# A change to a kernel

A Trainium2 kernel in Tile for eight cores. Each change is traced through the code before it is run; then its result is given, and at the end why.

## The inputs

From the reference program:

~~~python
kernel_name = 'mk_macaron_d1_jaxref_r8_82418e'
~~~

The reference program's inputs, by name, type and shape, before any split over the cores:

~~~text
L0_attn_u: bfloat16 [1, 2048, 256]
L0_attn_W_in: bfloat16 [1160, 256]
L0_attn_conv_w: bfloat16 [640, 4]
L0_attn_conv_b: bfloat16 [640]
L0_attn_dt_bias: bfloat16 [8]
L0_attn_A_log: bfloat16 [8]
L0_attn_D_param: bfloat16 [8]
L0_attn_norm_w: bfloat16 [512]
L0_attn_W_out: bfloat16 [256, 512]
L0_ffn_W_q: bfloat16 [256, 128]
L0_ffn_keys: bfloat16 [2, 64, 64]
L0_ffn_down_embed: bfloat16 [512, 256]
L0_ffn_up_embed: bfloat16 [512, 256]
L0_ffn_gate_w: bfloat16 [256, 1024]
L0_ffn_up_w: bfloat16 [256, 1024]
L0_ffn_down_w: bfloat16 [1024, 256]
~~~

## The kernel

This version passes the check below. Parts that the changes do not touch are left out, as marked.

~~~python
import ml_dtypes
import numpy as np
from concourse import mybir
import concourse.bass as bass
from concourse.libnrt import (
    PhysicalAddress,
    get_dma_mask_from_physical,
    logical_to_physical_core_id,
)
BF = mybir.dt.bfloat16
F32 = mybir.dt.float32
ACT = mybir.ActivationFunctionType
ALU = mybir.AluOpType
ENG = mybir.EngineType
GROUPS = [list(range(8))]
NEG = -1.0e30
def input_shard_spec():
    return {}
def _mask_table():
    tab = np.zeros((8, 18), np.float32)
    for c in range(8):
        tab[c, 16 + c // 4] = 1.0
        tab[c, 0:c] = 1.0
        tab[c, 8 + c : 16] = 1.0
    return tab
def _const_table():
    t = np.zeros((128, 400), np.float32)
    i = np.arange(128)
    t[:, 0:128] = np.eye(128)
    t[:, 128:256] = i[:, None] <= i[None, :]
    for b in range(3):
        for k in range(16):
            t[32 * b + k, 384 + k] = 1.0
    return t.astype(ml_dtypes.bfloat16)
# ... lines 35 to 48 left out
class K:
    def __init__(self, tc, ins, out, sb, pp):
        self.tc, self.nc, self.ins, self.out = tc, tc.nc, ins, out
        self.sb, self.pp = sb, pp
    def ps(self, name, dtype=F32):
        return self.pp.tile([128, 512 if dtype == F32 else 1024], dtype, tag="ps", name=name)
    def warm(self, n):
        for _ in range(n):
            self.nc.tensor.matmul(self.wps[:], self.zero[:, 0:128], self.zero[:], start=True, stop=True)
    def t(self, shape, dtype, name):
        return self.sb.tile(list(shape), dtype, name=name)
    def load(self):
        nc, ins, t = self.nc, self.ins, self.t
        u = ins["L0_attn_u"][0]
        win = ins["L0_attn_W_in"]
        ca = nc.inline_tensor(_const_table(), name="ctab")
        self.cA = t([128, 400], BF, "cA")
        self.winT = t([128, 2, 640], BF, "winT")
# ... lines 67 to 70 left out
        self.keys = t([128, 2, 64], BF, "keys")
        self.wq = t([128, 2, 128], BF, "wq")
# ... lines 73 to 81 left out
        self.cb = t([1, 640], BF, "cb")
        self.dtb = t([1, 8], BF, "dtb")
        self.alog = t([128, 8], BF, "alog")
        self.dpar = t([128, 8], BF, "dpar")
        self.mtab = t([128, 18], F32, "mtab")
        self.c3 = t([128, 2, 128], BF, "c3")
        self.ntab = t([128, 16, 64], BF, "ntab")
        a, s, g = nc.scalar, nc.sync, nc.gpsimd
        pid = s.partition_id()
        s.dma_start(out=self.xq[:], in_=u.rearrange("(s r) d -> r s d", s=2)[bass.ds(pid * 128, 128), :, :])
        s.dma_start(out=self.x[:], in_=u[bass.ds(pid * 256, 256), :].rearrange("(t p) d -> p t d", p=128))
        a.dma_start(out=self.cA[:], in_=ca[:, :])
        a.dma_start(out=self.cwn[:], in_=ins["L0_attn_conv_w"].rearrange("(b p) k -> p b k", p=128))
        a.dma_start(out=self.wq[:], in_=ins["L0_ffn_W_q"].rearrange("(k p) j -> p k j", p=128))
        for h in range(2):
            g.dma_start(out=self.keys[64 * h : 64 * h + 64], in_=ins["L0_ffn_keys"].rearrange("t d k -> d t k"))
        for k in range(2):
            s.dma_start_transpose(out=self.winT[:, k : k + 1, :], in_=win[512:1152, k * 128 : (k + 1) * 128])
        cols = lambda name, i: ins[name][:, i * 512 : (i + 1) * 512].rearrange("(k p) j -> p k j", p=128)
        for i in range(2):
            s.dma_start(out=self.gw[i][:], in_=cols("L0_ffn_gate_w", i))
            s.dma_start(out=self.uw[i][:], in_=cols("L0_ffn_up_w", i))
            if i == 0:
                s.dma_start(out=self.wdn[:], in_=win[1152:1160, :])
                s.dma_start(out=self.alog[:], in_=ins["L0_attn_A_log"][:].unsqueeze(0).broadcast_to((128, 8)))
        for k in range(2):
            s.dma_start_transpose(out=self.deT[:, k : k + 1, :], in_=ins["L0_ffn_down_embed"][:, k * 128 : (k + 1) * 128])
        s.dma_start(out=self.dw[:], in_=ins["L0_ffn_down_w"].rearrange("(k p) j -> p k j", p=128))
        s.dma_start(out=self.ue[:], in_=ins["L0_ffn_up_embed"].rearrange("(k p) j -> p k j", p=128))
        for k in range(2):
            s.dma_start_transpose(out=self.wzT[:, k : k + 1, :], in_=win[0:512, k * 128 : (k + 1) * 128])
        s.dma_start_transpose(out=self.woT[:], in_=ins["L0_attn_W_out"][:, :])
        bc = lambda name: ins[name][:].unsqueeze(0)
        s.dma_start(out=self.dtb[:], in_=bc("L0_attn_dt_bias"))
        tab = nc.inline_tensor(_mask_table(), name="mtab_d")
        s.dma_start(out=self.mtab[:], in_=tab[bass.ds(pid, 1), :].broadcast_to((128, 18)))
        s.dma_start(out=self.nw[:], in_=ins["L0_attn_norm_w"].rearrange("(k p) -> p k", p=128))
        s.dma_start(out=self.dpar[:], in_=bc("L0_attn_D_param").broadcast_to((128, 8)))
        s.dma_start(out=self.cb[:], in_=bc("L0_attn_conv_b"))
        ct = nc.inline_tensor(_decay_table(), name="ctab2")
        s.dma_start(out=self.c3[:].rearrange("p a b -> p (a b)"), in_=ct[:, 0:256])
        s.dma_start(out=self.ntab[:].rearrange("p a b -> p (a b)"), in_=ct[:, 256:1280])
        self.ident = self.cA[:, 0:128]
        self.sel = self.cA[0:96, 384:400]
    def taps_mm(self, b):
        p = self.ps("cw")
        pv = p[:].rearrange("p (a c) -> p a c", a=4)
        for tap in range(4):
            self.nc.tensor.matmul(pv[:, tap, :], self.cwn[:, b, tap : tap + 1].broadcast_to((128, 128)), self.ident, start=True, stop=True)
        return pv
    def taps_ev(self, b, pv, eng):
        eng(self.cwb[:, :, b * 128 : (b + 1) * 128], pv)
    def conv_weight(self, eng, k, tap):
        eng.tensor_tensor(self.wconv[:, k, tap, :], self.winT[:, k, :], self.cwb[:, tap, :], ALU.mult)
    def stats(self, src, st, mv, i):
        self.nc.vector.bn_stats(st[:, i, :], src)
        self.nc.vector.bn_aggr(mv[:, i, :], st[:, i, :])
    def rstd(self, dst, src, scale=1.0):
        a = self.nc.scalar
        a.activation(dst, src, ACT.Ln, scale=scale, bias=self.eps[:])
        a.activation(dst, dst, ACT.Exp, scale=-0.5)
    def norm(self, src, mv, rs, xn, i):
        self.nc.vector.tensor_scalar(xn[:, i, :], src, mv[:, i, 0:1], rs[:, i : i + 1], ALU.subtract, ALU.mult)
    def transpose_tile(self, pv, xn_i, t):
        for k in range(2):
            self.nc.tensor.transpose(pv[:, k, t, :], xn_i[:, k * 128 : (k + 1) * 128], self.ident)
    def gate_mm(self, xT, c2):
        nc = self.nc
        pg, pu = self.ps("pg"), self.ps("pu")
        gv, uv = (p[:].rearrange("p (a l) -> p a l", a=2) for p in (pg, pu))
        for w, v in ((self.gw, gv), (self.uw, uv)):
            for a in range(2):
                ch = c2 * 2 + a
                for k in range(2):
                    nc.tensor.matmul(v[:, a, :], w[ch // 4][:, k, (ch % 4) * 128 : (ch % 4 + 1) * 128], xT[:, k, :], start=k == 0, stop=k == 1)
        return gv, uv
    def gate_act(self, gv, nm):
        sg = self.sb.tile([128, 2, 256], BF, tag=nm + "sg", bufs=4, name="sg")
        self.nc.scalar.activation(sg[:], gv, ACT.Silu)
        return sg
    def gate_mul(self, sg, uv, hT, c2):
        self.nc.vector.tensor_tensor(hT[:, c2 * 2 : c2 * 2 + 2, :], sg[:], uv, ALU.mult)
    def gate_mul_pool(self, sg, uv, hT, c2):
        u = self.sb.tile([128, 2, 256], BF, tag="ucopy", bufs=2, name="ucopy")
        self.nc.scalar.copy(u[:], uv)
        self.nc.gpsimd.tensor_tensor(hT[:, c2 * 2 : c2 * 2 + 2, :], sg[:], u[:], ALU.mult)
    def gate_chunk(self, xT, c2, hT, nm):
        gv, uv = self.gate_mm(xT, c2)
        sg = self.gate_act(gv, nm)
        self.gate_mul(sg, uv, hT, c2)
    def dots(self, xT, sd, c2):
        nc = self.nc
        p = self.ps("dots")
        pv = p[:].rearrange("p (a l) -> p a l", a=2)
        for a in range(2):
            ch = c2 * 2 + a
            for k in range(2):
                nc.tensor.matmul(pv[:, a, :], self.deT[:, k, ch * 128 : (ch + 1) * 128], xT[:, k, :], start=k == 0, stop=k == 1)
        nc.scalar.activation(sd[:, c2 * 2 : c2 * 2 + 2, :], pv, ACT.Silu)
    def key_weights(self):
        nc = self.nc
        p = self.ps("wqT", BF)
        for k in range(2):
            nc.tensor.transpose(p[:, k * 128 : (k + 1) * 128], self.wq[:, k, :], self.ident)
        nc.vector.tensor_copy(self.wqT[:].rearrange("p k f -> p (k f)"), p[:, 0:256])
        w = [self.ps(f"wk{e}") for e in range(2)]
        for k in range(2):
            for e in range(2):
                nc.tensor.matmul(w[e][:, k * 128 : (k + 1) * 128], self.wqT[64 * e : 64 * e + 64, k, :], self.keys[64 * e : 64 * e + 64].rearrange("p s k -> p (s k)"), start=True, stop=True)
        return w
    def route_scores(self, rv, RM, nm):
        v = self.nc.vector
        m8 = self.t([128, 2, 2, 8], F32, f"{nm}m8")
        for x in range(2):
            for y in range(2):
                v.max(m8[:, x, y, :], rv[:, x, y, :])
        top = m8[:, :, :, 0:1]
        v.tensor_tensor(RM[:, :, :, 8:72], rv, top.broadcast_to((128, 2, 2, 64)), ALU.subtract)
        v.tensor_tensor(RM[:, :, :, 0:8], m8[:], top.broadcast_to((128, 2, 2, 8)), ALU.subtract)
    def outer(self, eng, dst, A, c0, n, e, op):
        eng.tensor_tensor(dst, A[:, 0, e, c0 : c0 + 8].unsqueeze(2).broadcast_to((128, 8, n)), A[:, 1, e, c0 : c0 + n].unsqueeze(1).broadcast_to((128, 8, n)), op)
    def route_exp(self, RM, nm):
        XE = self.t([128, 2, 2, 72], F32, f"{nm}XE")
        self.nc.scalar.activation(XE[:].rearrange("p a b c -> p (a b c)"), RM[:].rearrange("p a b c -> p (a b c)"), ACT.Exp)
        return XE
    def route_top(self, XE, nm):
        nc, t, v, g = self.nc, self.t, self.nc.vector, self.nc.gpsimd
        E = t([128, 2, 8, 64], F32, f"{nm}E")
        cE = t([128, 2, 8, 8], F32, f"{nm}cE")
        top = t([128, 2, 8], F32, f"{nm}top")
        z = t([128, 2], F32, f"{nm}z")
        rz = t([128, 2], F32, f"{nm}rz")
        dg = t([128, 2, 128], BF, f"{nm}dg")
        for e in (1, 0):
            self.outer(g, E[:, e], XE, 8, 64, e, ALU.mult)
        v.tensor_tensor(cE[:], XE[:, 0, :, 0:8].unsqueeze(3).broadcast_to((128, 2, 8, 8)), XE[:, 1, :, 0:8].unsqueeze(2).broadcast_to((128, 2, 8, 8)), ALU.mult)
        for e in range(2):
            v.max(top[:, e, :], cE[:, e].rearrange("p a b -> p (a b)"))
        v.tensor_reduce(z[:], top[:], mybir.AxisListType.X, ALU.add)
        v.reciprocal(rz[:], z[:])
        P = t([128, 2, 512], BF, f"{nm}P")
        acc = t([128, 2], F32, f"{nm}acc")
        return E, top, z, dg, P, acc, rz
    def route_dg(self, r, fn):
        for e in (1, 0):
            fn(r[3][:, e], r[6][:, e : e + 1])
    def route_p(self, r, e):
        v = self.nc.vector
        E, top, z, dg, P, acc, rz = r
        Ef = E[:, e].rearrange("p a b -> p (a b)")[:, 0:511]
        v.scalar_tensor_tensor(P[:, e, 0:511], Ef, top[:, e, 7:8], Ef, ALU.is_ge, ALU.mult, accum_out=acc[:, e : e + 1])
        v.tensor_tensor(P[:, e, 511:512], z[:, e : e + 1], acc[:, e : e + 1], ALU.subtract)
    def apply_mm(self, P, dg):
        p = self.ps("pT")
        pv = p[:].rearrange("p (c l) -> p c l", c=4)
        for ch in range(4):
            self.nc.tensor.matmul(pv[:, ch, :], P[:, ch * 128 : (ch + 1) * 128], dg, start=True, stop=True)
        return pv
    def apply_mul(self, pv, sd, hT, e, tt):
        sl = slice(tt * 64, tt * 64 + 64)
        sdv = sd[:].rearrange("p c (l two) -> p c l two", two=2)
        hv = hT[:, 8:12, :].rearrange("p c (l two) -> p c l two", two=2)
        self.nc.vector.tensor_tensor(hv[:, :, sl, e], sdv[:, :, sl, e], pv[:, :, sl], ALU.mult)
    def ffn_tail(self, hT, sd, r, steps, fin, fill=lambda: None):
        TT = (1, 0)
        P, dg = r[4], r[3]
        po = {tt: self.ps(f"po{tt}") for tt in TT}
        pv = {}
        for s in steps:
            if callable(s):
                s()
            elif s[0] == "P":
                self.route_p(r, s[1])
            elif s[0] == "T":
                pv[s[1]] = self.apply_mm(P[:, s[1]], dg[:, s[1]])
            else:
                for tt in TT:
                    self.down(po[tt], hT, tt, *s)
        for tt in TT:
            for e in (1, 0):
                self.apply_mul(pv[e], sd, hT, e, tt)
            self.down(po[tt], hT, tt, 8, 12)
        fill()
        for tt in TT:
            fin(tt, po[tt])
    def down(self, po, hT, t, c0, c1):
        for ch in range(c0, c1):
            w = self.dw[:, ch, :] if ch < 8 else self.ue[:, ch - 8, :]
            self.nc.tensor.matmul(po[:, 0:256], hT[:, ch, t * 128 : (t + 1) * 128], w, start=ch == 0, stop=ch == 11)
    def gather(self, dst, src, **kw):
        tc = self.tc
        with tc.collective(replica_groups=GROUPS, shared_outs=[dst], sems=1) as cc:
            (s,) = cc.sems
            inc = cc.remote_dma_broadcast_einops(dst, src, remote_sem=s, **kw)
            cc.wait_inc(s, inc, acquire=[dst])
    def phys(self, arm, r):
        return logical_to_physical_core_id(arm.logical - arm.logical % 8 + r, arm.node_id_4)
    def send(self, cc, arm, r, dst, src, sem):
        pa = PhysicalAddress.from_phys(self.phys(arm, r), node_id=arm.node_id_4)
        mask = get_dma_mask_from_physical(arm.pa.phys, pa.phys)
        cc.remote_dma(dst, src, remote_sem=sem, pid=pa.pnc, routing_id=pa.rid, dma_engine_mask=mask)
    def incs(self, arm, srcs, r):
        return sum(bin(get_dma_mask_from_physical(self.phys(arm, s), self.phys(arm, r))).count("1") for s in srcs)
    def prep(self):
# ... lines 286 to 288 left out
        self.ones_r = t([1, 128], BF, "ones_r")
        self.ones_f = t([128, 128], F32, "ones_f")
        self.upper = t([128, 128], F32, "upper")
        self.wqT = t([128, 2, 128], BF, "wqT")
        self.Wp = t([128, 2, 2, 2, 64], BF, "Wp")
        self.Wsel = t([128, 4, 64], BF, "Wsel")
        self.Ws2 = t([128, 4, 64], BF, "Ws2")
        self.ones_w = t([1, 256], BF, "ones_w")
        self.selp = t([96, 2, 4, 2, 64], BF, "selp")
        self.wconv = t([128, 2, 4, 640], BF, "wconv")
        self.wdtT = t([128, 2, 8], BF, "wdtT")
        self.aneg = t([128, 8], F32, "aneg")
# ... lines 301 to 304 left out
        self.FIN = t([128, 2, 7, 256], BF, "FIN")
        a.preload_act_table_set("natural_log_exp_and_others")
        self.zero = t([128, 512], BF, "zero")
        self.wps = self.pp.tile([128, 512], F32, tag="warm", bufs=1, name="warm")
        v.memset(self.zero[:], 0.0)
        self.warm(5)
        nc.sync.dma_start(out=self.FIN[:].rearrange("p a b c -> p (a b) c"), in_=self.zero[:, 0:256].unsqueeze(1).broadcast_to((128, 14, 256)))
        v.memset(self.ones_r[:], 1.0)
        v.memset(self.ones_w[:], 1.0)
        v.memset(self.ones_f[:], 1.0)
        v.memset(self.H1[:, 0, :], 0.0)
        v.memset(self.eps[:], 1e-5)
        for sp in self.sp:
            v.memset(sp[:], 1.0)
    def run(self):
        tc, nc, t = self.tc, self.nc, self.t
        v, g, a, T = nc.vector, nc.gpsimd, nc.scalar, nc.tensor
        TT = (1, 0)
        self.load()
        self.prep()
        st = t([128, 4, 6], F32, "f1st")
        mv = t([128, 4, 2], F32, "f1mv")
        rs = t([128, 4], F32, "f1rs")
        xn = t([128, 4, 256], BF, "f1xn")
        xT = t([128, 2, 256], BF, "xT1")
        xqT = t([128, 2, 256], BF, "xqT")
        src = [self.x[:, 0, :], self.x[:, 1, :], self.xq[:, 0, :], self.xq[:, 1, :]]
        def feat(i0):
            p = self.ps("tp", BF)
            pv = p[:, 0:512].rearrange("p (k t l) -> p k t l", k=2, t=2)
            for j in range(2):
                self.norm(src[i0 + j], mv, rs, xn, i0 + j)
                self.transpose_tile(pv, xn[:, i0 + j, :], j)
            return p
        cw = [self.taps_mm(b) for b in range(5)]
        self.taps_ev(0, cw[0], v.tensor_copy)
        for b in (1, 2, 3):
            self.taps_ev(b, cw[b], a.copy)
        for i in (2, 3):
            self.stats(src[i], st, mv, i)
        self.rstd(rs[:, 2:4], mv[:, 2:4, 1])
        self.taps_ev(4, cw[4], a.copy)
        for i in (0, 1):
            self.stats(src[i], st, mv, i)
        wk = self.key_weights()
        self.rstd(rs[:, 0:2], mv[:, 0:2, 1])
        for e in range(2):
            a.copy(self.Wp[:, e].rearrange("p k s c -> p (k s c)"), wk[e][:, 0:256])
        for k, tap in ((0, 3), (1, 3), (0, 2)):
            self.conv_weight(g, k, tap)
        self.warm(2)
        fq = feat(2)
        self.warm(1)
        fx = feat(0)
        self.warm(1)
        flat = lambda ap: ap.rearrange("p k l -> p (k l)")
        a.copy(flat(xqT[:]), fq[:, 0:512])
        v.tensor_copy(flat(xT[:]), fx[:, 0:512])
        self.vpid = v.partition_id()
        a.activation(self.aneg[:], self.alog[:], ACT.Exp)
        hT = t([128, 12, 256], BF, "f1hT")
        sd = t([128, 4, 256], BF, "f1sd")
        rp = self.ps("r")
        rv = rp[:, 0:256].rearrange("p (s e k) -> p s e k", s=2, e=2)
        for s in range(2):
            for k in range(2):
                T.matmul(rv[:, s], xqT[:, k, s * 128 : (s + 1) * 128], self.Wp[:, :, k, s, :], start=k == 0, stop=k == 1)
        RM = t([128, 2, 2, 72], F32, "f1RM")
        self.route_scores(rv, RM, "f1")
        gu = [self.gate_mm(xT, 0)]
        XE = self.route_exp(RM, "f1")
        a.preload_act_table_set("silu_and_others")
        self.conv_weight(v, 1, 2)
        r = self.route_top(XE, "f1")
        self.route_dg(r, lambda o, z: g.tensor_scalar(o, self.ident, z, None, ALU.mult))
        pd_ = self.ps("pwd", BF)
        for k in range(2):
            T.transpose(pd_[:, k * 8 : k * 8 + 8], self.wdn[:, k * 128 : (k + 1) * 128], self.ident[0:8, 0:8])
        mul = lambda i: (lambda: self.gate_mul(sg[i], gu[i][1], hT, i))
        steps = [("P", 1), mul(0), ("P", 0), (0, 2), mul(1), mul(2), ("T", 1), ("T", 0), (2, 4), (4, 6), (6, 8)]
        for i in (1, 2):
            gu.append(self.gate_mm(xT, i))
        sg = [self.gate_act(gu[i][0], "f1") for i in range(3)]
        gu.append(self.gate_mm(xT, 3))
        sg.append(self.gate_act(gu[3][0], "f1"))
        self.gate_mul_pool(sg[3], gu[3][1], hT, 3)
        self.dots(xT, sd, 0)
        self.dots(xT, sd, 1)
        a.preload_act_table_set("natural_log_exp_and_others")
        for k, tap in ((0, 1), (1, 1), (0, 0)):
            self.conv_weight(g, k, tap)
        g.tensor_copy(self.upper[:], self.cA[:, 128:256])
        g.tensor_copy(self.selp[:], self.sel.rearrange("p (t j h) -> p t h j", t=2, j=2).unsqueeze(4).broadcast_to((96, 2, 4, 2, 64)))
        a.copy(self.nwf[:], self.nw[:])
        Wv = self.Wp[:].rearrange("p e k s c -> p (e k) s c")
        a.activation(self.Wsel[:], Wv[:, :, 0, :], ACT.Copy, scale=self.mtab[:, 16:17])
        a.activation(self.Ws2[:], Wv[:, :, 1, :], ACT.Copy, scale=self.mtab[:, 17:18])
        g.tensor_tensor(self.Wsel[:], self.Wsel[:], self.Ws2[:], ALU.add)
        for h in range(4):
            a.activation(self.woT[:, h, :], self.woT[:, h, :], ACT.Copy, scale=self.nwf[:, h : h + 1])
        v.tensor_copy(self.wdtT[:].rearrange("p k h -> p (k h)"), pd_[:, 0:16])
        v.tensor_scalar(self.aneg[:], self.aneg[:], -1.0, None, ALU.mult)
        x1 = t([128, 2, 256], F32, "x1")
        lnt = self.ln_alloc("m")
        def fin(tt, po):
            v.scalar_tensor_tensor(x1[:, tt, :], po[:, 0:256], 0.5, self.x[:, tt, :], ALU.mult, ALU.add)
        self.ffn_tail(hT, sd, r, steps, fin, lambda: self.conv_weight(v, 1, 0))
        self.ln_stats(x1, lnt)
        x2, lnt = self.mamba(x1, lnt)
        self.ffn2(x2, lnt)
    def ln_alloc(self, nm):
        t = self.t
        return t([128, 2, 6], F32, nm + "st"), t([128, 2, 2], F32, nm + "mv"), t([128, 2], F32, nm + "rs"), t([128, 2, 256], BF, nm + "xn")
    def ln_stats(self, x, lnt):
        st, mv, rs, xn = lnt
        for tt in (1, 0):
            self.nc.vector.bn_stats(st[:, tt, :], x[:, tt, :])
        for tt in (1, 0):
            self.nc.vector.bn_aggr(mv[:, tt, :], st[:, tt, :])
        self.rstd(rs[:], mv[:, :, 1])
    def ln_norm2(self, x, lnt):
        st, mv, rs, xn = lnt
        for tt in (1, 0):
            self.norm(x[:, tt, :], mv, rs, xn, tt)
        p = [self.ps("tp", BF)[:, 0:256].rearrange("p (k t l) -> p k t l", k=2, t=1) for _ in range(2)]
        for tt in (1, 0):
            self.transpose_tile(p[tt], xn[:, tt, :], 0)
        return [q[:, :, 0, :] for q in p]
    def mamba(self, x1, lnt):
        tc, nc, t = self.tc, self.nc, self.t
        v, g, a, T = nc.vector, nc.gpsimd, nc.scalar, nc.tensor
        TT = (1, 0)
        h3 = lambda ap: ap.rearrange("p (h d) -> p h d", h=8)
        b3 = lambda ap: ap.unsqueeze(2).broadcast_to((128, 8, 64))
        xm = t([128, 2, 260], BF, "xm")
        h1 = t([128, 2, 3], BF, "h1")
        H1 = self.H1
        xs = t([128, 2, 512], BF, "xs")
# ... lines 443 to 447 left out
        def conv_begin(tt):
            px[tt] = self.ps(f"px{tt}")
            T.matmul(px[tt][:], self.ones_r[:], self.cb[:, 0:512], start=True, stop=False)
        def taps_of(tt, taps):
            for tap in taps:
                for k in range(2):
                    yield k, tap, tap == 0 and k == 1, xm[:, k, 1 + tap + tt * 128 : 129 + tap + tt * 128]
        def conv(tt, taps):
            for k, tap, last, lw in taps_of(tt, taps):
                T.matmul(px[tt][:], lw, self.wconv[:, k, tap, 0:512], start=False, stop=last)
        def z_proj(tt):
            pz = self.ps("pz")
            for k in range(2):
                T.matmul(pz[:], xm[:, k, 4 + tt * 128 : 132 + tt * 128], self.wzT[:, k, :], start=k == 0, stop=k == 1)
            return pz
        conv_begin(1)
        conv_begin(0)
        self.warm(5)
        pd = self.ps("pd")
        dv = pd[:, 0:16].rearrange("p (t h) -> p t h", t=2)
        pc = pd[:, 32:64]
        a.preload_act_table_set("softplus")
        pk = self.ln_norm2(x1, lnt)
        v.tensor_copy(xm[:, :, 132:260], pk[1])
        v.tensor_copy(xm[:, :, 4:132], pk[0])
        v.tensor_copy(h1[:], pk[1][:, :, 125:128])
        self.gather(H1[:, 1:9, :], h1[:].rearrange("p k c -> p (k c)"), repeat="R p f -> S p R f")
        diag = lambda o, w, n: g.tensor_tensor(o, self.ident.unsqueeze(1).broadcast_to((128, n, 128)), w.unsqueeze(2).broadcast_to((128, n, 128)), ALU.mult)
        for j in range(2):
            diag(self.dgD[:, 4 * j : 4 * j + 4, :], self.dpar[:, 4 * j : 4 * j + 4], 4)
        for tt in TT:
            for k in range(2):
                T.matmul(dv[:, tt, :], xm[:, k, 4 + tt * 128 : 132 + tt * 128], self.wdtT[:, k, :], start=k == 0, stop=False)
            T.matmul(dv[:, tt, :], self.ones_r[:], self.dtb[:], start=False, stop=True)
            if tt:
                pz1 = z_proj(1)
        dt = t([128, 2, 8], F32, "dt")
        a.activation(dt[:], dv, ACT.Softplus)
        a.preload_act_table_set("natural_log_exp_and_others")
        aa = t([128, 2, 8], F32, "aa")
        v.tensor_tensor(aa[:], dt[:], self.aneg[:].unsqueeze(1).broadcast_to((128, 2, 8)), ALU.mult)
        conv(1, (3,))
        af = aa[:].rearrange("p t h -> p (t h)")
        T.matmul(pc[:, 0:16], self.upper[:], af, start=True, stop=True)
        T.matmul(pc[:, 16:32], self.ones_f[:], af, start=True, stop=True)
        conv(1, (2, 1, 0))
        pt = self.ps("pt")[0:16, 0:128]
        T.matmul(pt, af, self.upper[:], start=True, stop=True)
        cum = t([128, 8, 8], F32, "cum")
        v.tensor_copy(cum[:, 0:4].rearrange("p a b -> p (a b)"), pc)
        c3 = self.c3
        r1 = t([16, 128], F32, "r1")
        r2 = t([16, 128], F32, "r2")
        mid = t([16, 128], BF, "mid")
        e4 = t([128, 4], F32, "e4")
        d4 = t([128, 4], F32, "d4")
        dgX = t([128, 4, 128], BF, "dgX")
        v.tensor_tensor(cum[:, 7, :], cum[:, 2, :], cum[:, 3, :], ALU.add)
        v.tensor_tensor(cum[:, 5:7, :], cum[:, 3:1:-1, :], cum[:, 1::-1, :], ALU.subtract)
        v.tensor_tensor(cum[:, 4, :], cum[:, 7, :], cum[:, 0, :], ALU.subtract)
        wd = t([128, 6, 8], F32, "wd")
        we = wd[:, 2:6]
# ... lines 510 to 516 left out
        ET = t([128, 8, 4], F32, "ET")
# ... lines 518 to 521 left out
        both = lambda ap: ap.unsqueeze(1).broadcast_to((16, 2, 128))
# ... lines 523 to 525 left out
        v.tensor_copy(c3[32:48], both(mid[:]))
        v.tensor_tensor(r2[:], r1[:], mid[:], ALU.subtract)
        v.tensor_copy(c3[64:80], both(r2[:]))
        conv(0, (3, 2, 1, 0))
        pbT = self.ps("pbT")[:, 0:256]
        T.matmul(pbT, self.cb[:, 512:640], self.ones_w[:], start=True, stop=False)
        for tap in (3, 2, 1, 0):
            for k in range(2):
                T.matmul(pbT, self.wconv[:, k, tap, 512:640], xm[:, k, 1 + tap : 257 + tap], start=False, stop=tap == 0 and k == 1)
        pz0 = z_proj(0)
        def x_silu(tt):
            for j in range(2):
                a.activation(xs[:, tt, j * 256 : (j + 1) * 256], px[tt][:, j * 256 : (j + 1) * 256], ACT.Silu)
        x_silu(1)
        a.activation(zs[:, 1, :], pz1[:], ACT.Silu)
        x_silu(0)
        a.activation(bT[:], pbT[0:64], ACT.Silu)
        a.activation(cT[64:128], pbT[64:128], ACT.Silu)
        a.activation(cT[0:64], pbT[64:128], ACT.Silu)
        a.activation(zs[:, 0, :], pz0[:], ACT.Silu)
        a.preload_act_table_set("natural_log_exp_and_others")
        ptB = self.ps("ptB", BF)
        for tt in range(2):
            T.transpose(ptB[:, tt * 64 : (tt + 1) * 64], bT[:, tt * 128 : (tt + 1) * 128], self.ident[0:64, 0:64])
        xw = t([128, 3, 512], BF, "xw")
        xdt = t([128, 2, 512], BF, "xdt")
        g.tensor_tensor(h3(xdt[:, 1, :]), h3(xs[:, 1, :]), b3(dt[:, 1, :]), ALU.mult)
        g.tensor_tensor(h3(xdt[:, 0, :]), h3(xs[:, 0, :]), b3(dt[:, 0, :]), ALU.mult)
        sp = self.sp
        wx = t([128, 7, 4], F32, "wx")
        m7 = lambda o: self.mtab[:, o : o + 7].unsqueeze(2).broadcast_to((128, 7, 4))
        hh = lambda ap, j: ap[:, j * 256 : (j + 1) * 256].rearrange("p (h d) -> p h d", h=4)
        def xw_half(i, tt, j):
            v.tensor_tensor(hh(xw[:, i, :], j), hh(xs[:, tt, :], j), we[:, i, 4 * j : 4 * j + 4].unsqueeze(2).broadcast_to((128, 4, 64)), ALU.mult)
        xw_half(1, 1, 0)
        v.tensor_tensor(sp[0][:, 0:7], ET[:, 1:8], m7(1), ALU.mult)
        xw_half(1, 1, 1)
        v.tensor_tensor(sp[0][:, 0:7], sp[0][:, 0:7], m7(9), ALU.add)
        xw_half(0, 0, 0)
        v.tensor_tensor(sp[1][:, 0:7], sp[0][:, 0:7], sp[0][:, 1:8], ALU.mult)
        xw_half(0, 0, 1)
        v.tensor_tensor(sp[2][:, 0:7], sp[1][:, 0:7], sp[1][:, 2:9], ALU.mult)
        v.tensor_copy(bn[:].rearrange("p a b -> p (a b)"), ptB[:, 0:128])
        v.tensor_tensor(wx[:], sp[2][:, 0:7], sp[2][:, 4:11], ALU.mult)
        pS = self.ps("pS")
        for j in range(2):
# ... lines 572 to 576 left out
        ST = t([128, 8, 256], BF, "ST")
# ... lines 578 to 582 left out
        L = t([128, 2, 8, 128], BF, "L")
        c96 = c3[0:96, 0, :]
        def e_block(tt):
            p = self.ps("pE")
            pv = p[:].rearrange("p (h l) -> p h l", h=4)
            for h in range(4):
                T.matmul(pv[:, h, :], self.selp[:, tt, h].rearrange("p a b -> p (a b)"), c96, start=True, stop=True)
            a.activation(ecum[:, tt], pv, ACT.Exp)
        def d_block(tt, hh):
            p = self.ps("pD")
            pv = p[:].rearrange("p (h l) -> p h l", h=4)
            o = tt * 8 + hh * 4
            for b in range(2):
                T.matmul(pv[:, :, b * 64 : (b + 1) * 64], c3[:, b, :], self.ntab[:, o : o + 4, :], start=b == 0, stop=False)
            for h in range(4):
                T.matmul(pv[:, h, :], self.sel[:, o + h : o + h + 1].broadcast_to((96, 128)), c96, start=False, stop=h == 3)
            a.activation(L[:, tt, hh * 4 : hh * 4 + 4, :], pv, ACT.Exp)
        def ce_mul(tt, eng):
            eng.tensor_tensor(ce[:, tt], ecum[:, tt], cT[:, tt * 128 : (tt + 1) * 128].unsqueeze(1).broadcast_to((128, 4, 128)), ALU.mult)
        def l_mul(tt):
            v.tensor_tensor(L[:, tt], L[:, tt], cb[:, tt : tt + 1, :].broadcast_to((128, 8, 128)), ALU.mult)
        pys = {}
        def y_diag(tt):
            for j in range(2):
                py = pys[tt, j] = self.ps(f"py{tt}{j}")
                for h in range(4):
                    hd = 4 * j + h
                    T.matmul(py[:, h * 64 : (h + 1) * 64], self.dgD[:, hd, :], xs[:, tt, hd * 64 : (hd + 1) * 64], start=h == 0, stop=False)
                    T.matmul(py[:, h * 64 : (h + 1) * 64], L[:, tt, hd, :], xdt[:, tt, hd * 64 : (hd + 1) * 64], start=False, stop=False)
        def y_state(tt, s):
            for j in range(2):
                b = j * 64
                for h in range(4):
                    T.matmul(pys[tt, j][:, h * 64 : (h + 1) * 64], ce[b : b + 64, tt, h, :], s[b : b + 64, h * 64 : (h + 1) * 64], start=False, stop=h == 3)
# ... lines 617 to 619 left out
        for tt in range(2):
# ... lines 621 to 652 left out
        y_state(1, s1)
        x2 = t([128, 2, 256], F32, "x2")
        yg = t([128, 2, 512], BF, "yg")
        sq = t([128, 512], BF, "sq")
        ss = t([128, 2], F32, "ss")
        rms = t([128, 2], F32, "rms")
        yT = t([128, 2, 4, 128], BF, "yT")
        lnt = self.ln_alloc("g")
        pyt, po = {}, {}
        def gated(tt):
            for j in range(2):
                v.tensor_tensor(yg[:, tt, j * 256 : (j + 1) * 256], pys[tt, j][:, 0:256], zs[:, tt, j * 256 : (j + 1) * 256], ALU.mult)
            a.activation(sq[:], yg[:, tt, :], ACT.Square, accum_out=ss[:, tt : tt + 1])
        def turn(tt):
            pyt[tt] = self.ps("pyt", BF)
            for c in range(4):
                T.transpose(pyt[tt][:, c * 128 : (c + 1) * 128], yg[:, tt, c * 128 : (c + 1) * 128], self.ident)
        def proj(tt):
            v.tensor_copy(yT[:, tt].rearrange("p c l -> p (c l)"), pyt[tt][:, 0:512])
            po[tt] = self.ps("pout")
            for c in range(4):
                T.matmul(po[tt][:, 0:256], yT[:, tt, c, :], self.woT[:, c, :], start=c == 0, stop=c == 3)
        def resid(tt):
            v.scalar_tensor_tensor(x2[:, tt, :], po[tt][:, 0:256], rms[:, tt : tt + 1], x1[:, tt, :], ALU.mult, ALU.add)
        gated(0)
        turn(0)
        gated(1)
        turn(1)
        self.rstd(rms[:], ss[:], 1.0 / 512.0)
        proj(0)
        proj(1)
        resid(0)
        resid(1)
        self.ln_stats(x2, lnt)
        return x2, lnt
    def ffn2(self, x2, lnt):
        tc, nc, t = self.tc, self.nc, self.t
        v, g, a, T = nc.vector, nc.gpsimd, nc.scalar, nc.tensor
        TT = (1, 0)
        xT = t([128, 2, 256], BF, "xT2")
        self.warm(4)
        pk = self.ln_norm2(x2, lnt)
        for tt in TT:
            v.tensor_copy(xT[:, :, tt * 128 : (tt + 1) * 128], pk[tt])
        rp = self.ps("r2")
        rv = rp[:, 0:256].rearrange("p (d e k) -> p d e k", d=2, e=2)
        for d in TT:
            for k in range(2):
                T.matmul(rv[:, d], xT[:, k, d * 128 : (d + 1) * 128], self.Wsel[:].rearrange("p (e k) c -> p e k c", e=2)[:, :, k, :], start=k == 0, stop=k == 1)
        RM = t([128, 2, 2, 72], F32, "f2RM")
        XE = t([128, 2, 2, 72], F32, "f2XE")
        self.route_scores(rv, RM, "f2")
        XEs = self.route_exp(RM, "f2s")
        a.preload_act_table_set("silu_and_others")
        row = lambda ap: ap.rearrange("p e c -> p (e c)")
        with tc.collective(replica_groups=GROUPS, shared_outs=[XE[:]], sems=1) as cc:
            (s,) = cc.sems
            for arm in tc.SwitchCoreId([ENG.Pool], n=128):
                rank = arm.logical % 8
                for d in range(2):
                    self.send(cc, arm, 2 * (rank % 4) + d, row(XE[:, rank // 4]), row(XEs[:, d]), s)
                cc.wait_inc(s, self.incs(arm, (rank // 2, 4 + rank // 2), rank), acquire=[XE[:]])
        hT = t([128, 12, 256], BF, "f2hT")
        sd = t([128, 4, 256], BF, "f2sd")
        gu, sg = [], []
        for i in range(4):
            gu.append(self.gate_mm(xT, i))
            sg.append(self.gate_act(gu[i][0], "f2"))
            if i == 0:
                self.gate_mul(sg[0], gu[0][1], hT, 0)
                r = self.route_top(XE, "f2")
            if i >= 2:
                self.gate_mul_pool(sg[i], gu[i][1], hT, i)
            if i == 3:
                self.route_dg(r, lambda o, z: a.activation(o, self.ident, ACT.Copy, scale=z))
        self.dots(xT, sd, 0)
        self.dots(xT, sd, 1)
        steps = [lambda: self.gate_mul(sg[1], gu[1][1], hT, 1), (0, 2), (2, 4), ("P", 1), ("P", 0), ("T", 1), (4, 6), ("T", 0), (6, 8)]
        fo = t([128, 2, 256], BF, "fin")
        FIN = self.FIN
        out = self.out[0].rearrange("(r t p) d -> t p r d", t=2, p=128)
        def fin(tt, po):
            v.scalar_tensor_tensor(fo[:, tt, :], po[:, 0:256], 0.5, x2[:, tt, :], ALU.mult, ALU.add)
        self.ffn_tail(hT, sd, r, steps, fin)
        with tc.collective(replica_groups=GROUPS, shared_outs=[FIN[:]], sems=2, stream="fin") as cc:
            for arm in tc.SwitchCoreId([ENG.Pool], n=128):
                rank = arm.logical % 8
# ... lines 740 to 746 left out
        for tt in TT:
            nc.sync.dma_start(out=out[tt][:, 0, :], in_=fo[:, tt, :])
        for tt in TT:
            nc.sync.dma_start(out=out[tt][:, 1:8, :], in_=FIN[:, tt])
def kernel(tc, ins, outs):
    with (
        tc.sbuf_pool(name="sb", bufs=1) as sb,
        tc.psum_pool(name="ps", bufs=7) as pp,
        tc.manual_schedule(),
    ):
        K(tc, ins, outs[0], sb, pp).run()
~~~

## The check

Each version is built for the chip and then run in the instruction-level simulator with its race detector on. The run must end, and the outputs must be finite and agree with the reference within bounds. A version can fail by a data race, a semaphore race, a deadlock, NaN or inf, wrong values, a read of memory that it has not written, or a refusal by the build. The simulator fills memory that was never written with NaN and refuses most reads of bytes that still belong to an earlier tile. Tile gives a tile its slot at its first write; tiles of one tag take their slots in the order in which the code first writes them, while other ready work may be reordered; a deadlock over slots is found when the kernel is built.

## Change 1, to the kernel above

~~~diff
--- before.py
+++ after.py
@@ -95,13 +95,13 @@
         a.dma_start(out=self.wq[:], in_=ins["L0_ffn_W_q"].rearrange("(k p) j -> p k j", p=128))
         for h in range(2):
             g.dma_start(out=self.keys[64 * h : 64 * h + 64], in_=ins["L0_ffn_keys"].rearrange("t d k -> d t k"))
-        for k in range(2):
-            s.dma_start_transpose(out=self.winT[:, k : k + 1, :], in_=win[512:1152, k * 128 : (k + 1) * 128])
         cols = lambda name, i: ins[name][:, i * 512 : (i + 1) * 512].rearrange("(k p) j -> p k j", p=128)
         for i in range(2):
             s.dma_start(out=self.gw[i][:], in_=cols("L0_ffn_gate_w", i))
             s.dma_start(out=self.uw[i][:], in_=cols("L0_ffn_up_w", i))
             if i == 0:
+                for k in range(2):
+                    s.dma_start_transpose(out=self.winT[:, k : k + 1, :], in_=win[512:1152, k * 128 : (k + 1) * 128])
                 s.dma_start(out=self.wdn[:], in_=win[1152:1160, :])
                 s.dma_start(out=self.alog[:], in_=ins["L0_attn_A_log"][:].unsqueeze(0).broadcast_to((128, 8)))
         for k in range(2):
@@ -133,9 +133,6 @@
         eng(self.cwb[:, :, b * 128 : (b + 1) * 128], pv)
     def conv_weight(self, eng, k, tap):
         eng.tensor_tensor(self.wconv[:, k, tap, :], self.winT[:, k, :], self.cwb[:, tap, :], ALU.mult)
-    def stats(self, src, st, mv, i):
-        self.nc.vector.bn_stats(st[:, i, :], src)
-        self.nc.vector.bn_aggr(mv[:, i, :], st[:, i, :])
     def rstd(self, dst, src, scale=1.0):
         a = self.nc.scalar
         a.activation(dst, src, ACT.Ln, scale=scale, bias=self.eps[:])
@@ -178,17 +175,6 @@
             for k in range(2):
                 nc.tensor.matmul(pv[:, a, :], self.deT[:, k, ch * 128 : (ch + 1) * 128], xT[:, k, :], start=k == 0, stop=k == 1)
         nc.scalar.activation(sd[:, c2 * 2 : c2 * 2 + 2, :], pv, ACT.Silu)
-    def key_weights(self):
-        nc = self.nc
-        p = self.ps("wqT", BF)
-        for k in range(2):
-            nc.tensor.transpose(p[:, k * 128 : (k + 1) * 128], self.wq[:, k, :], self.ident)
-        nc.vector.tensor_copy(self.wqT[:].rearrange("p k f -> p (k f)"), p[:, 0:256])
-        w = [self.ps(f"wk{e}") for e in range(2)]
-        for k in range(2):
-            for e in range(2):
-                nc.tensor.matmul(w[e][:, k * 128 : (k + 1) * 128], self.wqT[64 * e : 64 * e + 64, k, :], self.keys[64 * e : 64 * e + 64].rearrange("p s k -> p (s k)"), start=True, stop=True)
-        return w
     def route_scores(self, rv, RM, nm):
         v = self.nc.vector
         m8 = self.t([128, 2, 2, 8], F32, f"{nm}m8")
@@ -316,6 +302,7 @@
         v.memset(self.eps[:], 1e-5)
         for sp in self.sp:
             v.memset(sp[:], 1.0)
+        self.vpid = v.partition_id()
     def run(self):
         tc, nc, t = self.tc, self.nc, self.t
         v, g, a, T = nc.vector, nc.gpsimd, nc.scalar, nc.tensor
@@ -336,20 +323,30 @@
                 self.norm(src[i0 + j], mv, rs, xn, i0 + j)
                 self.transpose_tile(pv, xn[:, i0 + j, :], j)
             return p
-        cw = [self.taps_mm(b) for b in range(5)]
+        cw = {b: self.taps_mm(b) for b in (0, 1)}
+        wqp = self.ps("wqT", BF)
+        for k in range(2):
+            T.transpose(wqp[:, k * 128 : (k + 1) * 128], self.wq[:, k, :], self.ident)
+        for b in (2, 3, 4):
+            cw[b] = self.taps_mm(b)
         self.taps_ev(0, cw[0], v.tensor_copy)
-        for b in (1, 2, 3):
+        for b in (1, 2):
             self.taps_ev(b, cw[b], a.copy)
-        for i in (2, 3):
-            self.stats(src[i], st, mv, i)
+        for i in ((2, 3), (0, 1)):
+            for j in i:
+                v.bn_stats(st[:, j, :], src[j])
+            for j in i:
+                v.bn_aggr(mv[:, j, :], st[:, j, :])
+        v.tensor_copy(self.wqT[:].rearrange("p k f -> p (k f)"), wqp[:, 0:256])
         self.rstd(rs[:, 2:4], mv[:, 2:4, 1])
+        self.taps_ev(3, cw[3], a.copy)
+        self.rstd(rs[:, 0:2], mv[:, 0:2, 1])
         self.taps_ev(4, cw[4], a.copy)
-        for i in (0, 1):
-            self.stats(src[i], st, mv, i)
-        wk = self.key_weights()
-        self.rstd(rs[:, 0:2], mv[:, 0:2, 1])
-        for e in range(2):
-            a.copy(self.Wp[:, e].rearrange("p k s c -> p (k s c)"), wk[e][:, 0:256])
+        wk = self.ps("wk")
+        for k in range(2):
+            for e in range(2):
+                T.matmul(wk[:, (e * 2 + k) * 128 : (e * 2 + k + 1) * 128], self.wqT[64 * e : 64 * e + 64, k, :], self.keys[64 * e : 64 * e + 64].rearrange("p s k -> p (s k)"), start=True, stop=True)
+        a.copy(self.Wp[:].rearrange("p e k s c -> p (e k s c)"), wk[:])
         for k, tap in ((0, 3), (1, 3), (0, 2)):
             self.conv_weight(g, k, tap)
         self.warm(2)
@@ -358,10 +355,8 @@
         fx = feat(0)
         self.warm(1)
         flat = lambda ap: ap.rearrange("p k l -> p (k l)")
-        a.copy(flat(xqT[:]), fq[:, 0:512])
+        v.tensor_copy(flat(xqT[:]), fq[:, 0:512])
         v.tensor_copy(flat(xT[:]), fx[:, 0:512])
-        self.vpid = v.partition_id()
-        a.activation(self.aneg[:], self.alog[:], ACT.Exp)
         hT = t([128, 12, 256], BF, "f1hT")
         sd = t([128, 4, 256], BF, "f1sd")
         rp = self.ps("r")
@@ -394,42 +389,36 @@
         for k, tap in ((0, 1), (1, 1), (0, 0)):
             self.conv_weight(g, k, tap)
         g.tensor_copy(self.upper[:], self.cA[:, 128:256])
-        g.tensor_copy(self.selp[:], self.sel.rearrange("p (t j h) -> p t h j", t=2, j=2).unsqueeze(4).broadcast_to((96, 2, 4, 2, 64)))
         a.copy(self.nwf[:], self.nw[:])
-        Wv = self.Wp[:].rearrange("p e k s c -> p (e k) s c")
-        a.activation(self.Wsel[:], Wv[:, :, 0, :], ACT.Copy, scale=self.mtab[:, 16:17])
-        a.activation(self.Ws2[:], Wv[:, :, 1, :], ACT.Copy, scale=self.mtab[:, 17:18])
-        g.tensor_tensor(self.Wsel[:], self.Wsel[:], self.Ws2[:], ALU.add)
+        a.activation(self.aneg[:], self.alog[:], ACT.Exp)
         for h in range(4):
             a.activation(self.woT[:, h, :], self.woT[:, h, :], ACT.Copy, scale=self.nwf[:, h : h + 1])
         v.tensor_copy(self.wdtT[:].rearrange("p k h -> p (k h)"), pd_[:, 0:16])
-        v.tensor_scalar(self.aneg[:], self.aneg[:], -1.0, None, ALU.mult)
         x1 = t([128, 2, 256], F32, "x1")
         lnt = self.ln_alloc("m")
         def fin(tt, po):
             v.scalar_tensor_tensor(x1[:, tt, :], po[:, 0:256], 0.5, self.x[:, tt, :], ALU.mult, ALU.add)
-        self.ffn_tail(hT, sd, r, steps, fin, lambda: self.conv_weight(v, 1, 0))
-        self.ln_stats(x1, lnt)
+            self.ln_stats(x1, lnt, tt)
+        def fill():
+            self.conv_weight(v, 1, 0)
+            v.tensor_scalar(self.aneg[:], self.aneg[:], -1.0, None, ALU.mult)
+        self.ffn_tail(hT, sd, r, steps, fin, fill)
         x2, lnt = self.mamba(x1, lnt)
         self.ffn2(x2, lnt)
     def ln_alloc(self, nm):
         t = self.t
         return t([128, 2, 6], F32, nm + "st"), t([128, 2, 2], F32, nm + "mv"), t([128, 2], F32, nm + "rs"), t([128, 2, 256], BF, nm + "xn")
-    def ln_stats(self, x, lnt):
+    def ln_stats(self, x, lnt, tt):
         st, mv, rs, xn = lnt
-        for tt in (1, 0):
-            self.nc.vector.bn_stats(st[:, tt, :], x[:, tt, :])
-        for tt in (1, 0):
-            self.nc.vector.bn_aggr(mv[:, tt, :], st[:, tt, :])
-        self.rstd(rs[:], mv[:, :, 1])
-    def ln_norm2(self, x, lnt):
+        self.nc.vector.bn_stats(st[:, tt, :], x[:, tt, :])
+        self.nc.vector.bn_aggr(mv[:, tt, :], st[:, tt, :])
+        self.rstd(rs[:, tt : tt + 1], mv[:, tt, 1:2])
+    def ln_norm(self, x, lnt, tt):
         st, mv, rs, xn = lnt
-        for tt in (1, 0):
-            self.norm(x[:, tt, :], mv, rs, xn, tt)
-        p = [self.ps("tp", BF)[:, 0:256].rearrange("p (k t l) -> p k t l", k=2, t=1) for _ in range(2)]
-        for tt in (1, 0):
-            self.transpose_tile(p[tt], xn[:, tt, :], 0)
-        return [q[:, :, 0, :] for q in p]
+        self.norm(x[:, tt, :], mv, rs, xn, tt)
+        p = self.ps("tp", BF)[:, 0:256].rearrange("p (k t l) -> p k t l", k=2, t=1)
+        self.transpose_tile(p, xn[:, tt, :], 0)
+        return p[:, :, 0, :]
     def mamba(self, x1, lnt):
         tc, nc, t = self.tc, self.nc, self.t
         v, g, a, T = nc.vector, nc.gpsimd, nc.scalar, nc.tensor
@@ -462,35 +451,39 @@
             return pz
         conv_begin(1)
         conv_begin(0)
-        self.warm(5)
+        self.warm(3)
         pd = self.ps("pd")
         dv = pd[:, 0:16].rearrange("p (t h) -> p t h", t=2)
         pc = pd[:, 32:64]
         a.preload_act_table_set("softplus")
-        pk = self.ln_norm2(x1, lnt)
-        v.tensor_copy(xm[:, :, 132:260], pk[1])
-        v.tensor_copy(xm[:, :, 4:132], pk[0])
-        v.tensor_copy(h1[:], pk[1][:, :, 125:128])
+        def dt_proj(tt):
+            for k in range(2):
+                T.matmul(dv[:, tt, :], xm[:, k, 4 + tt * 128 : 132 + tt * 128], self.wdtT[:, k, :], start=k == 0, stop=False)
+            T.matmul(dv[:, tt, :], self.ones_r[:], self.dtb[:], start=False, stop=True)
+        pk = self.ln_norm(x1, lnt, 1)
+        v.tensor_copy(xm[:, :, 132:260], pk)
+        v.tensor_copy(h1[:], pk[:, :, 125:128])
         self.gather(H1[:, 1:9, :], h1[:].rearrange("p k c -> p (k c)"), repeat="R p f -> S p R f")
+        dt_proj(1)
+        conv(1, (3,))
+        pk = self.ln_norm(x1, lnt, 0)
+        v.tensor_copy(xm[:, :, 4:132], pk)
+        pz1 = z_proj(1)
+        dt_proj(0)
+        g.tensor_copy(self.selp[:], self.sel.rearrange("p (t j h) -> p t h j", t=2, j=2).unsqueeze(4).broadcast_to((96, 2, 4, 2, 64)))
         diag = lambda o, w, n: g.tensor_tensor(o, self.ident.unsqueeze(1).broadcast_to((128, n, 128)), w.unsqueeze(2).broadcast_to((128, n, 128)), ALU.mult)
         for j in range(2):
             diag(self.dgD[:, 4 * j : 4 * j + 4, :], self.dpar[:, 4 * j : 4 * j + 4], 4)
-        for tt in TT:
-            for k in range(2):
-                T.matmul(dv[:, tt, :], xm[:, k, 4 + tt * 128 : 132 + tt * 128], self.wdtT[:, k, :], start=k == 0, stop=False)
-            T.matmul(dv[:, tt, :], self.ones_r[:], self.dtb[:], start=False, stop=True)
-            if tt:
-                pz1 = z_proj(1)
         dt = t([128, 2, 8], F32, "dt")
         a.activation(dt[:], dv, ACT.Softplus)
         a.preload_act_table_set("natural_log_exp_and_others")
         aa = t([128, 2, 8], F32, "aa")
         v.tensor_tensor(aa[:], dt[:], self.aneg[:].unsqueeze(1).broadcast_to((128, 2, 8)), ALU.mult)
-        conv(1, (3,))
+        conv(1, (2,))
         af = aa[:].rearrange("p t h -> p (t h)")
         T.matmul(pc[:, 0:16], self.upper[:], af, start=True, stop=True)
         T.matmul(pc[:, 16:32], self.ones_f[:], af, start=True, stop=True)
-        conv(1, (2, 1, 0))
+        conv(1, (1, 0))
         pt = self.ps("pt")[0:16, 0:128]
         T.matmul(pt, af, self.upper[:], start=True, stop=True)
         cum = t([128, 8, 8], F32, "cum")
@@ -538,6 +531,9 @@
                 a.activation(xs[:, tt, j * 256 : (j + 1) * 256], px[tt][:, j * 256 : (j + 1) * 256], ACT.Silu)
         x_silu(1)
         a.activation(zs[:, 1, :], pz1[:], ACT.Silu)
+        Wv = self.Wp[:].rearrange("p e k s c -> p (e k) s c")
+        a.activation(self.Wsel[:], Wv[:, :, 0, :], ACT.Copy, scale=self.mtab[:, 16:17])
+        a.activation(self.Ws2[:], Wv[:, :, 1, :], ACT.Copy, scale=self.mtab[:, 17:18])
         x_silu(0)
         a.activation(bT[:], pbT[0:64], ACT.Silu)
         a.activation(cT[64:128], pbT[64:128], ACT.Silu)
@@ -550,6 +546,7 @@
         xw = t([128, 3, 512], BF, "xw")
         xdt = t([128, 2, 512], BF, "xdt")
         g.tensor_tensor(h3(xdt[:, 1, :]), h3(xs[:, 1, :]), b3(dt[:, 1, :]), ALU.mult)
+        g.tensor_tensor(self.Wsel[:], self.Wsel[:], self.Ws2[:], ALU.add)
         g.tensor_tensor(h3(xdt[:, 0, :]), h3(xs[:, 0, :]), b3(dt[:, 0, :]), ALU.mult)
         sp = self.sp
         wx = t([128, 7, 4], F32, "wx")
@@ -663,6 +660,7 @@
             for j in range(2):
                 v.tensor_tensor(yg[:, tt, j * 256 : (j + 1) * 256], pys[tt, j][:, 0:256], zs[:, tt, j * 256 : (j + 1) * 256], ALU.mult)
             a.activation(sq[:], yg[:, tt, :], ACT.Square, accum_out=ss[:, tt : tt + 1])
+            self.rstd(rms[:, tt : tt + 1], ss[:, tt : tt + 1], 1.0 / 512.0)
         def turn(tt):
             pyt[tt] = self.ps("pyt", BF)
             for c in range(4):
@@ -678,32 +676,47 @@
         turn(0)
         gated(1)
         turn(1)
-        self.rstd(rms[:], ss[:], 1.0 / 512.0)
         proj(0)
         proj(1)
-        resid(0)
-        resid(1)
-        self.ln_stats(x2, lnt)
+        for tt in range(2):
+            resid(tt)
+            self.ln_stats(x2, lnt, tt)
         return x2, lnt
     def ffn2(self, x2, lnt):
         tc, nc, t = self.tc, self.nc, self.t
         v, g, a, T = nc.vector, nc.gpsimd, nc.scalar, nc.tensor
         TT = (1, 0)
         xT = t([128, 2, 256], BF, "xT2")
-        self.warm(4)
-        pk = self.ln_norm2(x2, lnt)
-        for tt in TT:
-            v.tensor_copy(xT[:, :, tt * 128 : (tt + 1) * 128], pk[tt])
-        rp = self.ps("r2")
-        rv = rp[:, 0:256].rearrange("p (d e k) -> p d e k", d=2, e=2)
-        for d in TT:
-            for k in range(2):
-                T.matmul(rv[:, d], xT[:, k, d * 128 : (d + 1) * 128], self.Wsel[:].rearrange("p (e k) c -> p e k c", e=2)[:, :, k, :], start=k == 0, stop=k == 1)
+        self.warm(6)
+        a.preload_act_table_set("exp_and_others")
         RM = t([128, 2, 2, 72], F32, "f2RM")
         XE = t([128, 2, 2, 72], F32, "f2XE")
-        self.route_scores(rv, RM, "f2")
-        XEs = self.route_exp(RM, "f2s")
-        a.preload_act_table_set("silu_and_others")
+        XEs = t([128, 2, 2, 72], F32, "f2sXE")
+        m8 = t([128, 2, 2, 8], F32, "f2m8")
+        rv = {}
+        def scores(d):
+            rv[d] = self.ps(f"r2{d}")[:, 0:128].rearrange("p (e k) -> p e k", e=2)
+            for k in range(2):
+                T.matmul(rv[d], xT[:, k, d * 128 : (d + 1) * 128], self.Wsel[:].rearrange("p (e k) c -> p e k c", e=2)[:, :, k, :], start=k == 0, stop=k == 1)
+        def score_max(d):
+            for e in range(2):
+                v.max(m8[:, d, e, :], rv[d][:, e, :])
+        def score_exp(d):
+            top = m8[:, d, :, 0:1]
+            v.tensor_tensor(RM[:, d, :, 8:72], rv[d], top.broadcast_to((128, 2, 64)), ALU.subtract)
+            v.tensor_tensor(RM[:, d, :, 0:8], m8[:, d], top.broadcast_to((128, 2, 8)), ALU.subtract)
+            a.activation(XEs[:, d].rearrange("p b c -> p (b c)"), RM[:, d].rearrange("p b c -> p (b c)"), ACT.Exp)
+        pk = [self.ln_norm(x2, lnt, 0)]
+        v.tensor_copy(xT[:, :, 0:128], pk[0])
+        self.warm(1)
+        pk.append(self.ln_norm(x2, lnt, 1))
+        scores(0)
+        score_max(0)
+        v.tensor_copy(xT[:, :, 128:256], pk[1])
+        score_exp(0)
+        scores(1)
+        score_max(1)
+        score_exp(1)
         row = lambda ap: ap.rearrange("p e c -> p (e c)")
         with tc.collective(replica_groups=GROUPS, shared_outs=[XE[:]], sems=1) as cc:
             (s,) = cc.sems
@@ -717,10 +730,17 @@
         gu, sg = [], []
         for i in range(4):
             gu.append(self.gate_mm(xT, i))
+            if i == 0:
+                th = t([128, 2, 256], F32, "f2th")
+                g2 = t([128, 2, 256], BF, "f2g2")
+                a.activation(th[:], gu[0][0], ACT.Tanh, scale=0.5)
+                a.preload_act_table_set("silu_and_others")
+                v.scalar_tensor_tensor(g2[:], th[:], 1.0, gu[0][0], ALU.add, ALU.mult)
+                v.scalar_tensor_tensor(hT[:, 0:2, :], g2[:], 0.5, gu[0][1], ALU.mult, ALU.mult)
+                sg.append(None)
+                r = self.route_top(XE, "f2")
+                continue
             sg.append(self.gate_act(gu[i][0], "f2"))
-            if i == 0:
-                self.gate_mul(sg[0], gu[0][1], hT, 0)
-                r = self.route_top(XE, "f2")
             if i >= 2:
                 self.gate_mul_pool(sg[i], gu[i][1], hT, i)
             if i == 3:
~~~

### Trace

1. Hunks, in the diff's order.
- `load`: the `winT` transposes move behind `gw[0]` and `uw[0]` on the same sync queue.
- `stats` and `key_weights` are removed and inlined in `run`.
- `prep`: `self.vpid` is now set at its end.
- `run` start: tag "ps" tiles become cw0, cw1, wqT, cw2, cw3, cw4, wk. Statistics are reordered. Two key-weight tiles `wk0`, `wk1` become one `wk` bank, with one copy to `Wp`.
- The `xqT` copy goes from ScalarE to VectorE. The `aneg`, `selp`, `Wsel` and `Ws2` work moves later.
- `ln_stats` and `ln_norm` work per `tt`.
- `mamba`: dt projection and conv taps are reordered. `rstd` for `rms` is per `tt`.
- `ffn2`: scores are per `d` in `r20` and `r21`. The first gate chunk uses Tanh with two fused VectorE ops.

2. `winT`. It is written by `s.dma_start_transpose(out=self.winT[:, k : k + 1, :], ...)` and first read by `self.conv_weight(g, k, tap)`, later in code. All the printed plain DMA transposes stay on the sync queue, so they are still one stream. Tile supplies the waits.

3. `vpid` and statistics. Uses of `self.vpid` are in unprinted lines, but setting it earlier only precedes them. For i=(2,3), `bn_stats` writes `st[:, 2]` and `st[:, 3]`, then `bn_aggr` writes `mv[:, 2]` and `mv[:, 3]`; `rstd(rs[:, 2:4], mv[:, 2:4, 1])` follows. Pair (0,1) is the same. Each read has its writer above it.

4. PSUM slots at the start, seven in "ps". First writes: cw0=1, cw1=2, wqT=3, cw2=4, cw3=5, cw4=6, wk=7. The eighth, `tp` for `feat(2)`, needs one release. `taps_ev(0, cw[0], v.tensor_copy)` waits only on PE work already issued. `wqT` is drained by VectorE before `feat`. The `wk` matmuls wait on that copy, which waits on `x`, `xq` and the two transposes. No cycle appears.

5. `wk` addressing. Column block `(e * 2 + k) * 128` takes 0, 256, 128, 384 in issue order (k0e0, k0e1, k1e0, k1e1). The total is 512 fp32 = 2 KiB, one bank. `Wp` is [128, 2, 2, 2, 64] in order e, k, s, c, so the flat copy matches: block 2 is e=1, k=0. Values are in the right places.

6. `wk` accumulation bits. Each matmul has `start=True, stop=True`. A start clears bits over the bank, not data, and no block is accumulated afterwards. The clearing does no harm.

7. `wk` row tiles. Do the four matmuls use the same rows of the array? The operands are `self.wqT[64 * e : 64 * e + 64, k, :]` and `self.keys[64 * e : 64 * e + 64]`. For e=0 they start at partition 0 with K=64, row groups 0 and 1; for e=1 they start at partition 64, row groups 2 and 3. The Trainium skill's tensor-engine page says the row of the tile position follows the operands' start partition, and that matmuls on distinct row groups run concurrently, a few ns apart.
The output in all four cases is partitions 0 to 127 of one bank. Trip 1 (rows 0-63) writes columns 0-127; trip 2 (rows 64-127) writes columns 256-383; trips 3 and 4 alternate again.

8. What orders trip 1 against trip 2? Both are on PE, with no dependency between their operands once `wqT` and `keys` are ready. The Trainium skill's PSUM page states that different row tiles may not access one bank at the same time, that software must synchronise them, and that the collision is raised at four or more fp32 columns per matmul; here there are 128. Disjoint columns do not help, because the conflict is by bank and quadrant. Queue order between two PE instructions is the only order that Tile supplies, and across row tiles that is not enough. The removed code had `w = [self.ps(f"wk{e}") for e in range(2)]`, one bank per row tile, so the two halves could overlap without meeting. The printed lines put no wait between the e=0 and e=1 matmuls. This is a finding: a PSUM bank conflict.

9. Is the same pattern present elsewhere in printed code, which would cast doubt on it? `y_state` uses `b = j * 64` but writes `pys[tt, j]`, one tile per j. `conv_begin` uses K=1 from row 0, then K=128: those rows overlap. `d_block` mixes K=128 and K=96 from row 0, again overlapping. No other printed pair puts disjoint row tiles into one bank.

10. `ln_stats(x1, lnt, tt)`. fin runs tt=1 and then 0, each writing `x1[:, tt]`, `st`, `mv`, `rs[:, tt : tt + 1]`. `ln_norm(x1, lnt, 1)` reads only tt=1 slices. Writers precede readers.

11. `fill` scales `aneg` by -1 on VectorE after the ScalarE Exp. That Exp sits behind `dots` and before the rstd of `fin`, and needs nothing from `fill`. It holds no cycle. `aneg` is final before `aa` reads it.

12. `mamba` taps. `conv(1, (3,))` reads `xm` columns 132:260, written by the tt=1 copy. `conv(1, (2,))` reads 131:259, and the copy to 4:132 comes before it. Taps 3, 2, 1, 0 each occur once, and the stop falls on tap 0, k=1. In `pd`, dt_proj(1) closes before dt_proj(0) starts, so its cleared bits cost nothing.

13. `Wsel` and `Ws2` are written by ScalarE after `x_silu(1)`, added on Pool in SBUF, and read first in `scores(0)`. `selp` is written before `e_block` reads it.

14. `ffn2`. `scores(d)` writes [128, 2, 64], 128 fp32 columns, one bank per d. `XEs` is filled by both `score_exp` calls before the sends. Tanh: (tanh(x/2)+1)·x·0.5 is silu(x). Each `scalar_tensor_tensor` has one PSUM tensor (`gu[0][0]`, then `gu[0][1]`) and one SBUF tensor, which is legal. Steps use `sg[1]`, and chunks 2 and 3 use their own entries, so the `None` is never read. All three reads of chunk 0 precede `route_top`, so its `pg` and `pu` tiles are released without the collective.

15. Weighing. The rest of the change traces cleanly. The one fault is step 8, met early, in the key-weight matmuls, and it does not depend on data. The remaining doubt is whether the check models concurrent row tiles. The forecast is a PSUM bank conflict between the e=0 and e=1 matmuls into `wk`.

Verdict before the run: it fails with a data race (chance of passing: 22 in 100).

### Result

The version failed with a data race.

~~~text
concourse.bass_interp.WorkerRaceCondition: Worker process crashed during simulation: 1 (exit code 1), 2 (exit code 1), 3 (exit code 1), 4 (exit code 1), 5 (exit code 1), 6 (exit code 1), 7 (exit code 1), 8 (exit code 1)
Worker 1 raised bass_rust.PsumBankConflict: PSUM bank conflict (core 0): PE WRITE(wk_251) and the earlier PE WRITE(wk_251) both use PSUM bank 2, partitions 0-31, and nothing orders them: the earlier instruction is PE instruction #56 and engine PE is only synchronized with PE instructions through #30. PSUM collision: two Tensor Engine matmuls from different row tiles (stationary operands at SBUF partitions 0 and 64, tiling mode 64x128) write the same PSUM bank quadrant (partitions 0-127 and 0-127) without ordering. The PE array runs different row tiles of one tiling mode concurrently; on trn2 t [cut]
Prior Instruction I-252 :  PE Matmult wait:S[DMASW0_88]>=16 out=[dt.float32@wk_251_set:[[512, 128], [1, 128]]] in=[dt.bfloat16@keys_108_set:[[128, 64], [1, 128]], dt.bfloat16@wqT_163_set:[[256, 64], [1, 128]]] start_tensor_calc=True stop_tensor_calc=True tile_size=(64, 128) tile_position=(0, 0) ldweights=False  layer=timed_kernel
Current Instruction I-253 :  PE Matmult wait:S[DMASW1_88]>=16 out=[dt.float32@wk_251_set+256:[[512, 128], [1, 128]]] in=[dt.bfloat16@keys_108_set+8192:[[128, 64], [1, 128]], dt.bfloat16@wqT_163_set+16384:[[256, 64], [1, 128]]] start_tensor_calc=True stop_tensor_calc=True tile_size=(64, 128) tile_position=(64, 0) ldweights=False  layer=timed_kernel
Prior Instruction Traceback:
File "kernel.py", line 777, in kernel
K(tc, ins, outs[0], sb, pp).run()
File "kernel.py", line 348, in run
T.matmul(wk[:, (e * 2 + k) * 128 : (e * 2 + k + 1) * 128], self.wqT[64 * e : 64 * e + 64, k, :], self.keys[64 * e : 64 * e + 64].rearrange("p s k -> p (s k)"), start=True, stop=True)
Current Instruction Tr
~~~

## Trying a fix

Step 8 found this. `wk_251` is `wk`; I-252 (k=0, e=0) and I-253 (k=0, e=1) are its row tiles, at SBUF partitions 0 and 64, columns 0 and 256, in bank 2. A repair must give each row tile its own bank.

~~~diff
--- before.py
+++ after.py
@@ -343,9 +343,10 @@
         self.rstd(rs[:, 0:2], mv[:, 0:2, 1])
         self.taps_ev(4, cw[4], a.copy)
-        wk = self.ps("wk")
+        wk = [self.ps(f"wk{e}") for e in range(2)]
         for k in range(2):
             for e in range(2):
-                T.matmul(wk[:, (e * 2 + k) * 128 : (e * 2 + k + 1) * 128], self.wqT[64 * e : 64 * e + 64, k, :], self.keys[64 * e : 64 * e + 64].rearrange("p s k -> p (s k)"), start=True, stop=True)
-        a.copy(self.Wp[:].rearrange("p e k s c -> p (e k s c)"), wk[:])
+                T.matmul(wk[e][:, k * 128 : (k + 1) * 128], self.wqT[64 * e : 64 * e + 64, k, :], self.keys[64 * e : 64 * e + 64].rearrange("p s k -> p (s k)"), start=True, stop=True)
+        for e in range(2):
+            a.copy(self.Wp[:, e].rearrange("p k s c -> p (k s c)"), wk[e][:, 0:256])
         for k, tap in ((0, 3), (1, 3), (0, 2)):
             self.conv_weight(g, k, tap)
~~~

Both matmuls into one `wk` tile now come from the same row tile, and two live tiles never share a bank. The second tile is the eighth first write over seven slots; it needs only the release of `cw[0]` by `taps_ev(0, ...)`, which waits on no later work. The two copies fill 256 columns of `Wp` each, all 512. A later fault that the early crash hid is the remaining risk; the trace shows none. Chance of passing: 87 in 100.

The patched version passed the check.

The pass confirms that a tile per `e` removes the conflict, and that no later fault shows once the first is gone; the patched version was not run on a chip. It cures the fault and adds no order between the row tiles, so the two halves may still overlap. The sentence before the patch that a repair must give each row tile its own bank was too strict: an explicit wait between the row tiles in the one bank would also keep them apart. It gives up the one-bank `wk` and its one copy into `Wp`, and takes one more write over the seven slots. The rest of the change stays.

## Why change 1 failed

The rule that decides the case stands on the Trainium skill's PSUM page: different row tiles must not access one bank at the same time in a shared quadrant, and software has to keep them apart; disjoint columns do not help. Before the change, `w = [self.ps(f"wk{e}") for e in range(2)]` did that, with one bank per row tile.

A chip would be harmed: the page gives error 1004 from four fp32 columns per matmul, and here there are 128 (this kernel on a chip: not run).

The trace in hindsight. The forecast was right, and for the real cause. Steps 7 and 8 decided it, and they hold: they name the pair of row tiles and the removed protection `wk{e}`.

The count in step 4 holds for the failing version, where `tp` is the eighth first write of the tag; in the patched version the second key-weight tile is the eighth and `tp` the ninth.

The result settles the doubt in step 15: the check does model concurrent row tiles. Step 3 rested on unprinted uses of `self.vpid`. The trace named no second fault, and the patched version passes with the rest of the change kept.

To carry over. When a change packs matmul outputs into one PSUM bank, check the start partitions of the stationary operands: outputs of different row tiles of one tiling mode that share a quadrant need separate banks or an explicit order, even with disjoint columns.
